# A change to a kernel

A Trainium2 kernel in raw Bass. Each change is traced through the code before it is run; then its result is given, and at the end why.

## The inputs

From the reference program:

~~~python
kernel_name = 'mk_gnn_ffn_d1_gnn_r8_297c6f'
~~~

The reference program's inputs, by name, type and shape:

~~~text
x: float32 [12500, 256]
src: int32 [200000]
dst: int32 [200000]
edge_weight: float32 [200000]
L0_gnn_weight: float32 [256, 256]
L0_gnn_b: float32 [256]
L0_ffn_gamma: float32 [256]
L0_ffn_beta: float32 [256]
L0_ffn_Wr: float32 [256, 8]
L0_ffn_br: float32 [8]
L0_ffn_W1: float32 [8, 256, 512]
L0_ffn_b1: float32 [8, 512]
L0_ffn_W2: float32 [8, 512, 256]
L0_ffn_b2: float32 [8, 256]
~~~

## The kernel

This version passes the check below. Parts that the changes do not touch are left out, as marked.

~~~python
from contextlib import ExitStack
import concourse.bass as bass
from concourse import mybir
F32 = mybir.dt.float32
I32 = mybir.dt.int32
U32 = mybir.dt.uint32
BF16 = mybir.dt.bfloat16
F16 = mybir.dt.float16
ALU = mybir.AluOpType
ACT = mybir.ActivationFunctionType
AX_X = mybir.AxisListType.X
P = 128
NODES, D = 12500, 256
EDGES = 200000
EXPERTS, HID = 8, 512
EPS = 1e-5
NT = -(-NODES // P)
TAIL = NODES - (NT - 1) * P
KD, KH = D // P, HID // P
# ... lines 20 to 24 left out
BINS = NT + 1
# ... lines 26 to 29 left out
SLOTT = STEPS * PER
NSLOT = SLOTT * P
FAR = 1 << 20
BEYOND = float(1 << 25)
EROWS = 2 * P
NE = (2 * NODES + EXPERTS * (EROWS - 1)) // EROWS
NE += NE % 2
FILLS = 16
ECAP = (-(-NODES // EROWS) + 1) * EROWS
ZERO_AT = EXPERTS * ECAP
LANES = 7
# ... lines 41 to 46 stand in the diff
    return i * len(steps) + steps.index(name) + 1
def rounds(eng, n, body):
    body(0)
    with eng.Fori(1, n - 1) as i:
        body(i)
    body(n - 1)
def is_first(i):
    return isinstance(i, int) and i == 0
def is_last(i, n):
    return isinstance(i, int) and i == n - 1
# ... lines 57 to 59 left out
POS = ("int", "row", "col", "addr", "rec")
RT_DVE = ("stats", "aggr", "rstd", "scaled", "xn")
# ... lines 62 to 77 stand in the diff
        def sem(name):
            return ctx.enter_context(nc.semaphore(name))
        def sem2(name):
            return [sem(f"{name}{i}") for i in range(2)]
        acc = sb("acc", [P, NT, D])
        flat = acc[:, :, :].rearrange("p t d -> p (t d)")
        wsize = EXPERTS * KD * HID // 2
        w1h, w1l = (flat[:, k * wsize:(k + 1) * wsize].bitcast(F16)
                    .rearrange("p (e k n) -> p e k n", e=EXPERTS, k=KD) for k in range(2))
        w2h, w2l = (flat[:, k * wsize:(k + 1) * wsize].bitcast(F16)
# ... lines 88 to 96 stand in the diff
        src_sb, dst_sb = (flat[:, k * COLS:(k + 1) * COLS].bitcast(I32) for k in range(2))
        ew_sb = flat[:, 2 * COLS:3 * COLS]
        ramp_i = flat[:, 3 * COLS:3 * COLS + SLOTT].bitcast(I32)
        late = recs_f.rearrange("p t w -> p (t w)")
        y_rt = late[:, 0:2 * LANES * D].rearrange("p (b s n) -> p b s n", b=2, s=LANES)
        xnT_rt = late[:, 2 * LANES * D:3 * LANES * D].rearrange("p (s n) -> p s n", s=LANES)
        stats_at = 3 * LANES * D
        mv_x1 = late[:, stats_at:stats_at + 2 * NT].rearrange("p (t w) -> p t w", w=2)
        std_x1, rstd_x1, shift_x1 = (late[:, stats_at + k * NT:stats_at + (k + 1) * NT] for k in range(2, 5))
        ended = late[0:1, stats_at:stats_at + NE * EXPERTS].rearrange("p (j e) -> p j e", e=EXPERTS)
# ... lines 107 to 117 stand in the diff
        onesf = sb("onesf", [P, P])
        ident = sb("ident", [P, P])
        ident16 = sb("ident16", [P, P], F16)
# ... lines 121 to 128 left out
        work = sb("work", [P, 4 * KD * HID])
        one_hots = BINS * PER // 2
        hot = work[:, 0:2 * one_hots].bitcast(BF16).rearrange("p (s b c) -> p s b c", s=2, b=BINS)
        numbers = work[:, 2 * one_hots:3 * one_hots].bitcast(BF16).rearrange("p (b c) -> p b c", b=BINS)
        prod = work[:, 3 * one_hots:3 * one_hots + 2 * BINS * GRP].rearrange("p (s b c) -> p s b c", s=2, b=BINS)
# ... lines 134 to 143 stand in the diff
        bintile_i = sb("bintile_i", [P, BINS], I32)
        bintile = sb("bintile", [P, BINS])
# ... lines 146 to 169 left out
        em8 = sb("em8", [P, EXPERTS])
        b1_rows = sb("b1_rows", [EXPERTS * KH, P])
        b1T = sb("b1T", [P, EXPERTS * KH])
        logits = sb("logits", [P, LANES, EXPERTS])
# ... lines 174 to 192 stand in the diff
        etile = sb("etile", [P, EXPERTS])
        eend = sb("eend", [P, EXPERTS])
# ... lines 195 to 202 stand in the diff
        def counts(b):
            return bank[b][:, 0:NG].rearrange("p (b c) -> p b c", c=GRP)
        def hot_of(sub, gidx):
            return hot[:, sub, :, GRP * gidx:GRP * gidx + GRP]
        s_src, s_edge, s_par = sem("s_src"), sem("s_edge"), sem("s_par")
# ... lines 208 to 213 stand in the diff
        s_mid, s_base, s_based, s_colT, s_ends, s_tbl = (sem(n) for n in (
            "s_mid", "s_base", "s_based", "s_colT", "s_ends", "s_tbl"))
        s_rank, s_read, s_count, s_red, s_pos = (sem(n) for n in (
            "s_rank", "s_read", "s_count", "s_red", "s_pos"))
        s_scat = sem2("s_scat")
        s_xin, s_ln_dve, s_ln_act, s_ln_pe, s_hst = (sem2(n) for n in (
            "s_xin", "s_ln_dve", "s_ln_act", "s_ln_pe", "s_hst"))
        s_recin = sem2("s_recin")
        s_row = [sem(f"s_row{k}") for k in range(PER)]
        s_pick, s_sum, s_acc = sem("s_pick"), sem("s_sum"), sem("s_acc")
        s_rt_dve, s_rt_act, s_rtT_pe, s_rtT_act, s_lg_pe, s_x1st = (sem(n) for n in (
# ... lines 225 to 240 stand in the diff
            eng.sem_inc(s_held[which], 1)
        def loads(eng, ap, top):
            return nc.values_load_multi_w_load_instructions(
                ap, engines=(eng.engine,), min_val=0, max_val=top, skip_runtime_bounds_check_because="a table of the program's own")[1]
# ... lines 245 to 250 left out
        def _(sp):
# ... lines 252 to 264 left out
            sp.wait_ge(s_zero, 2)
            part = SLOTT // FILLS
            grid = edges_sorted.rearrange("(p t) w -> p t w", p=P)
# ... lines 268 to 274 stand in the diff
                    n = TAIL if is_last(i, NP_) and sub else P
                    if not is_first(i):
                        sp.wait_ge(s_ln_dve[sub], done(LN_DVE, "norm", i - 1))
                    sp.dma_start(xin[0:n, sub, :], x_rows[bass.ds(t * P, n), :]).then_inc(s_xin[sub], 16)
                for sub in range(2):
                    t = 2 * i + sub
                    sp.wait_ge(s_ln_act[sub], done(LN_ACT, "h", i))
                    sp.dma_start(h_rows[bass.ds(t * P, P), :], h_out[:, sub, :]).then_inc(s_hst[sub], 16)
# ... lines 283 to 285 left out
            def sorted_step(i):
                for sub in range(2):
                    step = 2 * i + sub
                    if not is_first(i):
                        sp.wait_ge(s_sum, PER * (step - 1))
# ... lines 291 to 315 stand in the diff
            def expert_step(i):
# ... lines 317 to 346 stand in the diff
            g.iota(ramp_i, [[1, SLOTT]], base=0, channel_multiplier=0).then_inc(s_const, 1)
            g.iota(numbers[:, :, :], [[1, BINS], [0, PER]], base=0, channel_multiplier=0,
                   allow_small_or_imprecise_dtypes=True).then_inc(s_numbers, 1)
# ... lines 350 to 354 left out
            g.affine_select(out=tri[:, :], in_=tri[:, :], compare_op=ALU.is_gt, fill=0.0, base=0,
                            pattern=[[1, P]], channel_multiplier=-1).then_inc(s_const, 1)
            g.affine_select(out=rest[:, :], in_=rest[:, :], compare_op=ALU.is_ge, fill=0.0, base=0,
                            pattern=[[-1, P]], channel_multiplier=1).then_inc(s_const, 1)
            g.affine_select(out=ident[:, :], in_=ident[:, :], compare_op=ALU.not_equal, fill=1.0, base=0,
# ... lines 360 to 366 stand in the diff
                    held(pool, "pool", s_pos, done(POS, "rec", 2 * i + sub))
                    for k in range(PER):
                        pool.indirect_dma_start(
                            out=edges_sorted[:, :],
                            out_offset=bass.IndirectOffsetOnAxis(ap=addr[:, sub, k:k + 1], axis=0),
                            in_=rec_out[:, sub, k, :], in_offset=None,
                            bounds_check=NSLOT - 1, oob_is_err=False).then_inc(s_scat[sub], 16)
            rounds(pool, NP_, scatter_step)
            pool.wait_ge(s_cleared, 2)
            for sub in range(2):
                pool.wait_ge(s_hst[sub], 16 * NP_)
            def gather_step(i):
                for sub in range(2):
                    step = 2 * i + sub
                    held(pool, "pool", s_recin[sub], 16 * (i + 1))
                    for k in range(PER):
                        if k % 4 == 0 and not (is_first(i) and sub == 0):
                            held(pool, "pool", s_sum, PER * step - PER + k + 4)
                        pool.indirect_dma_start(
                            out=rows[:, k, :], out_offset=None, in_=h_rows[:, :],
                            in_offset=bass.IndirectOffsetOnAxis(ap=rec_in[:, sub, k, 0:1], axis=0),
                            bounds_check=NODES - 1, oob_is_err=False).then_inc(s_row[k], 16)
            rounds(pool, STEPS // 2, gather_step)
            def dispatch_turns(i):
# ... lines 391 to 419 stand in the diff
            pe.wait_ge(s_made, 7)
            pe.wait_ge(s_const, 9)
            def hist_step(i):
                for sub in range(2):
                    pe.wait_ge(s_hot, 2 * i + sub + 1)
                    for gidx in range(GRPS):
                        last = mm(counts(gidx % 2), ones[:, :], hot_of(sub, gidx),
                                  start=is_first(i) and sub == 0 and gidx < 2,
                                  stop=is_last(i, NP_) and sub == 1 and gidx >= GRPS - 2, skip_group_check=True)
                    last.then_inc(s_hist, 1)
            rounds(pe, NP_, hist_step)
            pe.wait_ge(s_ends, 1)
            mm(bank[2][0:NT, 0:1], binend[0:1, 0:NT], onesf[0:1, 0:1], start=True, stop=True).then_inc(s_colT, 1)
# ... lines 433 to 436 left out
            pe.wait_ge(s_past, 1)
# ... lines 438 to 442 left out
            def rank(t, sub, gidx):
                if gidx == 0:
                    pe.wait_ge(s_hot, t + (NT + 1))
# ... lines 446 to 451 left out
            def ln_T(i, sub):
                pe.wait_ge(s_ln_dve[sub], done(LN_DVE, "norm", i))
                for k in range(KD):
                    last = nc.tensor.transpose(bank[2 + sub][:, k * P:(k + 1) * P],
                                               normed[:, sub, k * P:(k + 1) * P], ident[:, :])
                last.then_inc(s_ln_pe[sub], 1)
            def ln_h(i, sub):
                pe.wait_ge(s_ln_act[sub], done(LN_ACT, "nT", i))
                for k in range(KD):
                    last = mm(bank[4 + sub][:, 0:D], normedT[:, sub, k * P:(k + 1) * P], gw_sb[:, k, :],
# ... lines 462 to 542 left out
            def expert_step(i):
                exp = loads(pe, tile_expert[0:1, bass.ds(2 * i, 2)], EXPERTS - 1)
                for sub in range(2):
                    xT = ex_xT[:, sub, :].rearrange("p (w k n) -> p w k n", w=2, k=KD)
                    pe.wait_ge(s_exT_act[sub], i + 1)
                    for c in range(KH):
                        for k in range(KD):
                            w = [t[:, bass.ds(exp[sub], 1), k, c * P:(c + 1) * P].rearrange("p a n -> p (a n)")
                                 for t in (w1h, w1l)]
                            last = pairs_mm(bank[4 * sub + 1 + c // 2][:, c % 2 * EROWS:(c % 2 + 1) * EROWS],
# ... lines 553 to 557 left out
                for sub in range(2):
                    pe.wait_ge(s_ex_dve[sub], done(EX_DVE, "low_b", i))
                    for h in range(2):
                        for c in range(KH):
# ... lines 562 to 564 left out
                            last = pairs_mm(bank[4 * sub + 3][:, h * D:(h + 1) * D],
# ... lines 566 to 570 left out
        def _(act):
# ... lines 572 to 615 left out
            def y_of(turn, b):
                for k in range(LANES):
                    at = LANES * turn + k
# ... lines 619 to 624 stand in the diff
                    turn = 2 * i + b
                    act.wait_ge(s_rt_dve, done(RT_DVE, "aggr", turn))
                    a.activation(std_rt[:, :], mv_rt[:, :, 1], ACT.Sqrt, bias=eps[:, 0:1]).then_inc(s_rt_act, 1)
                    if not (is_last(i, TURNS // 2) and b):
# ... lines 629 to 634 stand in the diff
                    a.copy(pairs[:, b, :, 0:D], y_rt[:, b]).then_inc(s_rt_act, 1)
                    for k in range(0, LANES, 2):
                        n = min(2, LANES - k)
                        act.wait_ge(s_rtT_pe, lane_banks * turn + k // 2 + 1)
                        a.copy(xnT_rt[:, k:k + n, :],
# ... lines 640 to 655 stand in the diff
            def take_xT(i):
                for sub in range(2):
                    act.wait_ge(s_exT_pe[sub], i + 1)
                    a.copy(ex_xT[:, sub, :], bank[4 * sub][:, :].bitcast(F16)).then_inc(s_exT_act[sub], 1)
            take_xT(0)
            def expert_step(i):
                exp = loads(act, tile_expert[0:1, bass.ds(2 * i, 2)], EXPERTS - 1)
                for sub in range(2):
                    for half in range(2):
                        held(act, "act", s_ex_pe[sub], done(EX_PE, ("up_a", "up_b")[half], i))
                        for c in range(2 * half, 2 * half + 2):
                            last = a.activation(ex_h[:, sub, c * EROWS:(c + 1) * EROWS],
# ... lines 668 to 670 left out
                        last.then_inc(s_ex_act[sub], 1)
# ... lines 672 to 675 left out
        def _(dve):
            v = nc.vector
            link_count = [0]
            def link(ins, s=s_mid):
                link_count[0] += 1
                ins.then_inc(s, 1)
                dve.wait_ge(s, link_count[0])
            v.memset(src_sb[:, :], NT * P).then_inc(s_made, 1)
# ... lines 684 to 688 left out
            v.memset(xin[:, :, :], 0.0).then_inc(s_made, 1)
            v.memset(chosen[:, :, :], 0.0)
# ... lines 691 to 696 stand in the diff
            link(v.tensor_scalar(ramp_i[:, 0:COLS], src_sb[:, :], 7, None, ALU.arith_shift_right))
# ... lines 698 to 705 left out
            link(v.tensor_scalar(em8[:, :], ramp[:, 0:EXPERTS], float(EXPERTS), None, ALU.subtract))
            dve.wait_ge(s_const, 9)
# ... lines 708 to 714 stand in the diff
            def hist_step(i):
                for sub in range(2):
                    if not is_first(i):
# ... lines 718 to 720 left out
            dve.wait_ge(s_hist, NT)
# ... lines 722 to 738 left out
            v.tensor_scalar(past[0:NT, :], ramp[0:NT, :], endcol[0:NT, 0:1], None, ALU.is_ge).then_inc(s_past, 1)
            quarter = SLOTT // 4
            for q in range(4):
                dve.wait_ge(s_tbl, 4)
                v.tensor_scalar(tile_bin[0:1, q * quarter:(q + 1) * quarter], bank[3 + q][0:1, 0:quarter],
                                float(NT - 1), None, ALU.min).then_inc(s_tbl, 1)
# ... lines 745 to 823 left out
            def stats_turn(i):
                for k in range(LANES):
                    last = v.bn_stats(stats_rt[:, k, :], acc[:, bass.ds(LANES * i + k, 1), :]
                                      .rearrange("p a d -> p (a d)"))
                last.then_inc(s_stats, 1)
                held(dve, "dve", s_stats, 3 * i + 1)
                for k in range(LANES):
                    last = v.bn_aggr(mv_rt[:, k, :], stats_rt[:, k, :])
                last.then_inc(s_stats, 1)
                dve.wait_ge(s_stats, 3 * i + 2)
                v.tensor_copy(mv_x1[:, bass.ds(LANES * i, LANES), :], mv_rt[:, :, :]).then_inc(s_stats, 1)
            rounds(dve, TURNS, stats_turn)
            dve.wait_ge(s_stats, 3 * TURNS)
# ... lines 837 to 840 left out
            v.scalar_tensor_tensor(out=shift_x1[:, :], in0=mv_x1[:, :, 0], scalar=-1.0, in1=rstd_x1[:, :],
                                   op0=ALU.mult, op1=ALU.mult).then_inc(s_scale, 1)
            def over_experts(ap):
                return ap.unsqueeze(2).broadcast_to([P, LANES, EXPERTS])
            def over_lanes(ap):
                return ap.unsqueeze(1).broadcast_to([P, LANES, EXPERTS])
            def low_parts(turn, b):
                dve.wait_ge(s_rt_act, done(RT_ACT, "high", turn))
                v.tensor_tensor(pairs[:, b, :, D:HL], y_rt[:, b], pairs[:, b, :, 0:D], ALU.subtract).then_inc(s_low, 1)
            def top_two(turn, last_turn):
                def top(name, ins):
                    ins.then_inc(s_top, 1)
                    dve.wait_ge(s_top, done(TOP, name, turn))
                def largest(c, values):
                    n = c + 1
# ... lines 856 to 863 stand in the diff
                    logits[:, :, :], bank[4][:, 0:LANES * EXPERTS].rearrange("p (t e) -> p t e", e=EXPERTS),
                    over_lanes(br_sb[:, :]), ALU.add))
# ... lines 866 to 869 left out
                if last_turn:
                    v.tensor_scalar(hots[:, :, LANES - 1, :], hots[:, :, LANES - 1, :], valid[:, 0:1], None,
# ... lines 872 to 880 stand in the diff
                    dve.wait_ge(s_place, done(PLACE, name, turn))
                dve.wait_ge(s_prefix, turn + 1)
                counted = bank[5][:, 0:(LANES + 1) * EXPERTS].rearrange("p (t e) -> p t e", e=EXPERTS)
                place("slot", v.tensor_tensor(slot[:, :, :], counted[:, 0:LANES, :], over_lanes(taken[:, :]), ALU.add))
                v.tensor_tensor(taken[:, :], taken[:, :], counted[:, LANES, :], ALU.add).then_inc(s_place, 1)
                place("own", v.tensor_tensor(own[:, :, :, :], hots[:, :, :, :],
                                             slot[:, :, :].unsqueeze(1).broadcast_to([P, 2, LANES, EXPERTS]), ALU.mult))
                place("sum", v.tensor_reduce(own_slot[:, :, :], own[:, :, :, :], AX_X, ALU.add))
# ... lines 889 to 895 stand in the diff
                    v.scalar_tensor_tensor(out=low[:, e].rearrange("p k n -> p (k n)"), in0=w_in[:, e % 2, n, :],
                                           scalar=WSCALE, in1=high[:, e].rearrange("p k n -> p (k n)"),
                                           op0=ALU.mult, op1=ALU.subtract).then_inc(s_wlow, 1)
            def router_turns(i):
                for b in range(2):
                    turn = 2 * i + b
                    first_turn = is_first(i) and b == 0
                    def lanes(one):
                        for k in range(LANES):
                            last = one(k)
                        last.then_inc(s_rt_dve, 1)
                    def stats_of(k):
                        dve.wait_ge(s_y, LANES * turn + k + 1)
# ... lines 909 to 915 left out
                    dve.wait_ge(s_rt_act, done(RT_ACT, "std", turn))
                    v.reciprocal(rstd_rt[:, :], std_rt[:, :]).then_inc(s_rt_dve, 1)
                    dve.wait_ge(s_rt_dve, done(RT_DVE, "rstd", turn))
# ... lines 919 to 921 left out
                    dve.wait_ge(s_rt_dve, done(RT_DVE, "scaled", turn))
# ... lines 923 to 940 left out
            router_turns(TURNS // 2 - 1)
            low_parts(TURNS - 1, 1)
            for e in range(2, 4):
# ... lines 944 to 950 stand in the diff
            link(v.tensor_scalar(count[:, :], count[:, :], float(EROWS - 1), None, ALU.add))
# ... lines 952 to 962 left out
            link(v.tensor_reduce(tile_sum[:, :], ended, AX_X, ALU.add))
            link(v.tensor_tensor(tile_sum[:, :], tile_sum[:, :], steps, ALU.add))
            link(v.tensor_scalar(tile_block[:, :], tile_sum[:, :], float(ZERO_AT // EROWS), None, ALU.min))
# ... lines 966 to 989 stand in the diff
                        dve.wait_ge(s_ex_act[sub], done(EX_ACT, ("gelu_a", "gelu_b")[half], i))
                        v.tensor_copy(ex_hh[:, sub, part], ex_h[:, sub, part]).then_inc(s_ex_dve[sub], 1)
                        dve.wait_ge(s_ex_dve[sub], done(EX_DVE, ("high_a", "high_b")[half], i))
                        v.tensor_tensor(ex_hl[:, sub, part], ex_h[:, sub, part], ex_hh[:, sub, part],
# ... lines 994 to 1032 stand in the diff
    import numpy as _np
    import concourse.bacc as _bacc
# ... lines 1035 to 1046 left out
~~~

## The check

Each version is built for the chip and then run in the instruction-level simulator with its race detector on. The run must end, and the outputs must be finite and agree with the reference within bounds. A version can fail by a data race, a semaphore race, a deadlock, NaN or inf, wrong values, a read of memory that it has not written, or a refusal by the build. The simulator fills memory that was never written with NaN and refuses most reads of bytes that still belong to an earlier tile.

## Change 1, to the kernel above

~~~diff
--- before.py
+++ after.py
@@ -41,6 +41,8 @@
 TURNS = NT // LANES
 assert TURNS * LANES == NT and TURNS % 2 == 0
 HL = 2 * D
+NOTE = 4
+ROW = HL // 2 + NOTE
 WSCALE = 64.0
 HUGE = 3.0e38
 def done(steps, name, i):
@@ -62,16 +64,15 @@
 RT_ACT = ("std", "high")
 TOP = ("logits", "max1", "equal1", "number1", "first1", "hot1", "masked",
        "max2", "equal2", "number2", "first2", "hot2", "chosen")
-PLACE = ("slot", "taken", "own", "sum", "int", "keep")
+PLACE = ("slot", "taken", "own", "sum", "int")
+GATES = ("node", "next", "first", "total", "gate1", "gate2")
 EX_PE = ("up_a", "up_b", "down")
 EX_ACT = ("gelu_a", "gelu_b")
-EX_DVE = ("high_a", "low_a", "high_b", "low_b", "y")
+EX_DVE = ("high_a", "low_a", "high_b", "low_b", "y", "gated")
 def gnn_moe(nc, x, src, dst, edge_weight, gw, gb, gamma, beta, wr, br, w1, b1, w2, b2, out):
     h_rows = nc.dram_tensor("h_rows", (NT * P, D), F32).ap()
     edges_sorted = nc.dram_tensor("edges_sorted", (NSLOT, 4), I32).ap()
-    x1_rows = nc.dram_tensor("x1_rows", (NT * P, D), F32).ap()
-    expert_in = nc.dram_tensor("expert_in", (ZERO_AT + EROWS, HL), F16).ap()
-    expert_out = nc.dram_tensor("expert_out", (NE * EROWS, D), F32).ap()
+    expert_in = nc.dram_tensor("expert_in", (ZERO_AT + EROWS, ROW), I32).ap()
     with ExitStack() as ctx:
         def sb(name, shape, dt=F32):
             return ctx.enter_context(nc.sbuf_tensor(name, shape, dt))
@@ -88,9 +89,6 @@
                     .rearrange("p (e k n) -> p e k n", e=EXPERTS, k=KH) for k in range(2, 4))
         b2_sb = flat[:, 4 * wsize:4 * wsize + EXPERTS * D].rearrange("p (e n) -> p e n", e=EXPERTS)
         assert 4 * wsize + EXPERTS * D <= NT * D
-        csize = 2 * LANES * D
-        got1, got2, x1_in, summed = (flat[:, k * csize:(k + 1) * csize]
-                                     .rearrange("p (b s n) -> p b s n", b=2, s=LANES) for k in range(4))
         recs = sb("recs", [P, COLS, 4], I32)
         recs_f = recs[:, :, :].bitcast(F32)
         bins16 = sb("bins16", [P, COLS], BF16)
@@ -107,11 +105,15 @@
         ex_xT = late[:, 0:4 * EROWS].bitcast(F16).rearrange("p (s n) -> p s n", s=2)
         ex_hh, ex_hl = (late[:, 4 * EROWS * (1 + k):4 * EROWS * (2 + k)].bitcast(F16)
                         .rearrange("p (s n) -> p s n", s=2) for k in range(2))
+        ex_row = late[:, 12 * EROWS:12 * EROWS + 4 * ROW].rearrange("p (s h n) -> p s h n", s=2, h=2)
+        ex_words, ex_x = (late[:, 12 * EROWS:12 * EROWS + 4 * ROW].bitcast(dt)
+                          .rearrange("p (s h n) -> p s h n", s=2, h=2) for dt in (I32, F16))
+        assert 12 * EROWS + 4 * ROW <= stats_at
         fill = sb("fill", [P, SLOTT // FILLS, 4], I32)
         fill_f = fill[:, :, :].bitcast(F32)
         ramp = sb("ramp", [P, SLOTT])
         past = sb("past", [P, SLOTT], BF16)
-        zeros = sb("zeros", [P, EROWS // P * HL], F16)
+        empty = sb("empty", [P, EROWS // P, ROW], I32)
         tri = sb("tri", [P, P], BF16)
         rest = sb("rest", [P, P], BF16)
         ones = sb("ones", [P, P], BF16)
@@ -134,10 +136,11 @@
         w_in = work[:, :].rearrange("p (b w n) -> p b w n", b=2, w=2)
         rows = sb("rows", [P, PER, D])
         rows_flat = rows[:, :, :].rearrange("p k d -> p (k d)")
-        pairs = rows_flat[:, 0:2 * LANES * D].bitcast(F16).rearrange("p (b s n) -> p b s n", b=2, s=LANES)
+        pairs = rows_flat[:, 0:2 * LANES * ROW].bitcast(F16).rearrange("p (b s n) -> p b s n", b=2, s=LANES)
+        notes = rows_flat[:, 0:2 * LANES * ROW].rearrange("p (b s n) -> p b s n", b=2, s=LANES)[:, :, :, D:ROW]
+        row_words = rows_flat[:, 0:2 * LANES * ROW].bitcast(I32).rearrange("p (b s n) -> p b s n", b=2, s=LANES)
         ex_h = rows_flat[:, 0:8 * EROWS].rearrange("p (s n) -> p s n", s=2)
         ex_y = rows_flat[:, 8 * EROWS:12 * EROWS].rearrange("p (s h n) -> p s h n", s=2, h=2)
-        ex_x = rows_flat[:, 12 * EROWS:16 * EROWS].bitcast(F16).rearrange("p (s h n) -> p s h n", s=2, h=2)
         totals, base = (rows_flat[:, k * CHAINS * BINS:(k + 1) * CHAINS * BINS]
                         .rearrange("p (c b) -> p c b", c=CHAINS) for k in range(2))
         binsum = sb("binsum", [P, BINS])
@@ -174,19 +177,21 @@
         masked = sb("masked", [P, LANES, EXPERTS])
         hots = sb("hots", [P, 2, LANES, EXPERTS])
         vals = sb("vals", [P, 2, LANES])
-        first = sb("first", [P, LANES])
+        first = sb("first", [P, 2, LANES])
+        node = sb("node", [P, LANES])
         chosen = sb("chosen", [P, LANES + 1, EXPERTS], BF16)
         slot = sb("slot", [P, LANES, EXPERTS])
         own = sb("own", [P, 2, LANES, EXPERTS])
         own_slot = sb("own_slot", [P, 2, LANES])
         taken = sb("taken", [P, EXPERTS])
         taken_i = sb("taken_i", [1, EXPERTS], I32)
-        slots_f = sb("slots_f", [P, 2, NT])
-        part = sb("part", [P, 2, NT])
-        near = sb("near", [P, 2, NT])
-        slots = sb("slots", [P, 2, NT], I32)
         slot_st = sb("slot_st", [P, 2, 2, LANES], I32)
-        gate = sb("gate", [P, NT, 2])
+        note = sb("note", [P, 2, 2, NOTE])
+        is_top = sb("is_top", [P, 2, 2])
+        gate_top = sb("gate_top", [P, 2, 2])
+        gate_second = sb("gate_second", [P, 2, 2])
+        gate = sb("gate", [P, 2, 2])
+        node_st = sb("node_st", [P, 2, 2], I32)
         gap = sb("gap", [P, EXPERTS])
         count = sb("count", [P, EXPERTS])
         etile_i = sb("etile_i", [P, EXPERTS], I32)
@@ -195,8 +200,9 @@
         tile_sum = sb("tile_sum", [1, NE])
         tile_expert = sb("tile_expert", [1, NE], I32)
         tile_block = sb("tile_block", [1, NE], I32)
-        dn = sb("dn", [P, NT])
-        den = sb("den", [P, NT])
+        less = sb("less", [P, LANES])
+        ratio = sb("ratio", [P, LANES])
+        total = sb("total", [P, LANES])
         bank = [ctx.enter_context(nc.psum_tensor(f"bank{i}", [P, 512], F32)) for i in range(8)]
         NG = GRP * BINS
         assert NG <= 512
@@ -208,6 +214,8 @@
         s_const, s_made, s_recs = sem("s_const"), sem("s_made"), sem("s_recs")
         s_fill, s_zero, s_zeroed = sem("s_fill"), sem("s_zero"), sem("s_zeroed")
         s_stats, s_scale, s_stdx = sem("s_stats"), sem("s_scale"), sem("s_stdx")
+        s_gates, s_note, s_pass = sem("s_gates"), sem2("s_note"), sem("s_pass")
+        s_less, s_ratio = sem("s_less"), sem("s_ratio")
         s_top, s_place, s_prefix, s_valid, s_tail = (sem(n) for n in (
             "s_top", "s_place", "s_prefix", "s_valid", "s_tail"))
         s_hot, s_hist = sem("s_hot"), sem("s_hist")
@@ -225,16 +233,14 @@
             "s_rt_dve", "s_rt_act", "s_rtT_pe", "s_rtT_act", "s_lg_pe", "s_x1st"))
         s_y, s_low = sem("s_y"), sem("s_low")
         s_b1, s_b1T, s_b1c, s_b2 = sem("s_b1"), sem("s_b1T"), sem("s_b1c"), sem("s_b2")
-        s_exp, s_past, s_etab = sem("s_exp"), sem("s_past"), sem("s_etab")
+        s_past, s_etab = sem("s_past"), sem("s_etab")
         s_disp = sem2("s_disp")
         s_win, s_whigh, s_wlow = sem2("s_win"), sem("s_whigh"), sem("s_wlow")
         s_exin, s_ex_pe, s_ex_act, s_ex_dve, s_exst = (
             sem2("s_exin"), sem2("s_ex_pe"), sem2("s_ex_act"), sem2("s_ex_dve"), sem2("s_exst"))
         s_exT_pe, s_exT_act = sem2("s_exT_pe"), sem2("s_exT_act")
-        s_cx, s_cidx, s_cg, s_cdve, s_out = (sem2(n) for n in (
-            "s_cx", "s_cidx", "s_cg", "s_cdve", "s_out"))
         s_numbers = sem("s_numbers")
-        s_gate, s_cleared = sem("s_gate"), sem("s_cleared")
+        s_cleared = sem("s_cleared")
         s_held = {n: sem(f"s_held_{n}") for n in ("pool", "act", "dve")}
         def held(eng, which, s, value):
             eng.wait_ge(s, value)
@@ -268,7 +274,7 @@
             for k in range(FILLS):
                 sp.dma_start(grid[:, k * part:(k + 1) * part, :], fill[:, :, :]).then_inc(s_fill, 16)
             sp.dma_start(expert_in[ZERO_AT:ZERO_AT + EROWS, :].rearrange("(p t) d -> p (t d)", p=P),
-                         zeros[:, :]).then_inc(s_zeroed, 16)
+                         empty[:, :, :].rearrange("p t d -> p (t d)")).then_inc(s_zeroed, 16)
             def node_tile(i):
                 for sub in range(2):
                     t = 2 * i + sub
@@ -291,25 +297,26 @@
                     sp.dma_start(rec_in[:, sub, :, :],
                                  grid[:, bass.ds(step * PER, PER), :]).then_inc(s_recin[sub], 16)
             rounds(sp, STEPS // 2, sorted_step)
-            x1_grid = x1_rows.rearrange("(t p) d -> p t d", p=P)
+            out_grid = out[0:(NT - 1) * P, :].rearrange("(t p) d -> p t d", p=P)
             sp.wait_ge(s_acc, SLOTT)
             for k in range(LANES):
-                sp.dma_start(x1_grid[:, k * TURNS:(k + 1) * TURNS, :],
-                             acc[:, k * TURNS:(k + 1) * TURNS, :]).then_inc(s_x1st, 16)
+                n = min(TURNS, NT - 1 - k * TURNS)
+                sp.dma_start(out_grid[:, k * TURNS:k * TURNS + n, :],
+                             acc[:, k * TURNS:k * TURNS + n, :]).then_inc(s_x1st, 16)
+            sp.dma_start(out[(NT - 1) * P:NODES, :], acc[0:TAIL, NT - 1, :]).then_inc(s_x1st, 16)
             sp.wait_ge(s_tail, 1)
             tails = loads(sp, taken_i[0:1, :], ZERO_AT - EROWS)
             for e in range(EXPERTS):
                 sp.dma_start(expert_in[bass.ds(tails[e], EROWS), :].rearrange("(p t) d -> p (t d)", p=P),
-                             zeros[:, :]).then_inc(s_zeroed, 16)
+                             empty[:, :, :].rearrange("p t d -> p (t d)")).then_inc(s_zeroed, 16)
             for b in range(2):
                 sp.wait_ge(s_disp[b], 32 * LANES * (TURNS // 2))
             sp.wait_ge(s_zeroed, 16 * (EXPERTS + 1))
             sp.wait_ge(s_etab, 1)
             in_grid = expert_in.rearrange("(t h p) d -> p t h d", p=P, h=2)
-            out_grid = expert_out.rearrange("(t p) d -> p t d", p=P)
             def load_rows(i, sub):
                 block_at = loads(sp, tile_block[0:1, bass.ds(2 * i + sub, 1)], ZERO_AT // EROWS)[0]
-                sp.dma_start(ex_x[:, sub], in_grid[:, bass.ds(block_at, 1), :, :]
+                sp.dma_start(ex_words[:, sub], in_grid[:, bass.ds(block_at, 1), :, :]
                              .rearrange("p a h d -> p (a h) d")).then_inc(s_exin[sub], 16)
             for sub in range(2):
                 load_rows(0, sub)
@@ -317,30 +324,9 @@
                 if not is_last(i, NE // 2):
                     for sub in range(2):
                         sp.wait_ge(s_exT_pe[sub], i + 1)
+                        sp.wait_ge(s_note[sub], i + 1)
                         load_rows(i + 1, sub)
-                for sub in range(2):
-                    sp.wait_ge(s_ex_dve[sub], done(EX_DVE, "y", i))
-                    sp.dma_start(out_grid[:, bass.ds(2 * (2 * i + sub), 2), :], ex_y[:, sub])\
-                        .then_inc(s_exst[sub], 16)
             rounds(sp, NE // 2, expert_step)
-            for sub in range(2):
-                sp.wait_ge(s_exst[sub], 16 * (NE // 2))
-            out_full = out[0:(NT - 1) * P, :].rearrange("(t p) d -> p t d", p=P)
-            def combine_turns(i):
-                for b in range(2):
-                    if not is_first(i):
-                        sp.wait_ge(s_cdve[b], 2 * LANES * i)
-                    sp.dma_start(x1_in[:, b], x1_grid[:, bass.ds(LANES * (2 * i + b), LANES), :])\
-                        .then_inc(s_cx[b], 16)
-                for b in range(2):
-                    n = LANES - 1 if is_last(i, TURNS // 2) and b else LANES
-                    sp.wait_ge(s_cdve[b], 2 * LANES * (i + 1))
-                    sp.dma_start(out_full[:, bass.ds(LANES * (2 * i + b), n), :], summed[:, b, 0:n, :])\
-                        .then_inc(s_out[b], 16)
-            rounds(sp, TURNS // 2, combine_turns)
-            sp.dma_start(out[(NT - 1) * P:NODES, :], summed[0:TAIL, 1, LANES - 1, :]).then_inc(s_out[1], 16)
-            sp.wait_ge(s_out[0], 16 * (TURNS // 2))
-            sp.wait_ge(s_out[1], 16 * (TURNS // 2) + 16)
         @block.gpsimd
         def _(pool):
             g = nc.gpsimd
@@ -360,7 +346,8 @@
                             pattern=[[-1, P]], channel_multiplier=1).then_inc(s_const, 1)
             g.affine_select(out=valid[:, :], in_=valid[:, :], compare_op=ALU.is_ge, fill=0.0, base=TAIL - 1,
                             pattern=[[0, 1]], channel_multiplier=-1).then_inc(s_const, 1)
-            g.memset(zeros[:, :], 0.0).then_inc(s_zero, 1)
+            g.iota(node[:, :], [[P, LANES]], base=0, channel_multiplier=1,
+                   allow_small_or_imprecise_dtypes=True).then_inc(s_numbers, 1)
             pool.wait_ge(s_fill, 16 * FILLS)
             def scatter_step(i):
                 for sub in range(2):
@@ -391,29 +378,32 @@
                 for b in range(2):
                     turn = 2 * i + b
                     held(pool, "pool", s_low, turn + 1)
-                    held(pool, "pool", s_place, done(PLACE, "int", turn))
+                    held(pool, "pool", s_gates, done(GATES, "gate2", turn))
                     for k in range(LANES):
                         n = TAIL if is_last(i, TURNS // 2) and b and k == LANES - 1 else P
                         for c in range(2):
                             pool.indirect_dma_start(
                                 out=expert_in[:, :],
                                 out_offset=bass.IndirectOffsetOnAxis(ap=slot_st[0:n, b, c, k:k + 1], axis=0),
-                                in_=pairs[0:n, b, k, :], in_offset=None,
+                                in_=row_words[0:n, b, k, :], in_offset=None,
                                 bounds_check=ZERO_AT - 1, oob_is_err=False).then_inc(s_disp[b], 16)
             rounds(pool, TURNS // 2, dispatch_turns)
+            pool.wait_ge(s_x1st, 16 * (LANES + 1))
+            def add_step(i):
+                for sub in range(2):
+                    held(pool, "pool", s_ex_dve[sub], done(EX_DVE, "gated", i))
+                    if sub:
+                        held(pool, "pool", s_exst[0], 32 * (i + 1))
+                    elif not is_first(i):
+                        held(pool, "pool", s_exst[1], 32 * i)
+                    for h in range(2):
+                        pool.indirect_dma_start(
+                            out=out[:, :], out_offset=bass.IndirectOffsetOnAxis(ap=node_st[:, sub, h:h + 1], axis=0),
+                            in_=ex_y[:, sub, h, :], in_offset=None, compute_op=ALU.add,
+                            bounds_check=NODES - 1, oob_is_err=False).then_inc(s_exst[sub], 16)
+            rounds(pool, NE // 2, add_step)
             for sub in range(2):
-                pool.wait_ge(s_exst[sub], 16 * (NE // 2))
-            def fetch_turns(i):
-                for b in range(2):
-                    held(pool, "pool", s_cidx[b], i + 1)
-                    for k in range(LANES):
-                        n = TAIL if is_last(i, TURNS // 2) and b and k == LANES - 1 else P
-                        for c, got in enumerate((got1, got2)):
-                            pool.indirect_dma_start(
-                                out=got[0:n, b, k, :], out_offset=None, in_=expert_out[:, :],
-                                in_offset=bass.IndirectOffsetOnAxis(ap=slot_st[0:n, b, c, k:k + 1], axis=0),
-                                bounds_check=NE * EROWS - 1, oob_is_err=False).then_inc(s_cg[b], 16)
-            rounds(pool, TURNS // 2, fetch_turns)
+                pool.wait_ge(s_exst[sub], 32 * (NE // 2))
         @block.tensor
         def _(pe):
             mm = nc.tensor.matmul
@@ -619,6 +609,9 @@
                     a.activation(y_rt[:, b, k, :], acc[:, bass.ds(at, 1), :].rearrange("p a d -> p (a d)"),
                                  ACT.Identity, bias=shift_x1[:, bass.ds(at, 1)],
                                  scale=rstd_x1[:, bass.ds(at, 1)]).then_inc(s_y, 1)
+            def ratio_of(turn):
+                act.wait_ge(s_less, turn + 1)
+                a.activation(ratio[:, :], less[:, :], ACT.Exp).then_inc(s_ratio, 1)
             y_of(0, 0)
             def router_turns(i):
                 for b in range(2):
@@ -629,6 +622,8 @@
                         if not (is_first(i) and b == 0):
                             held(act, "act", s_low, turn)
                         y_of(turn + 1, 1 - b)
+                    if not (is_first(i) and b == 0):
+                        ratio_of(turn - 1)
                     if not is_first(i):
                         held(act, "act", s_disp[b], 32 * LANES * i)
                     act.wait_ge(s_rt_dve, done(RT_DVE, "xn", turn))
@@ -640,16 +635,15 @@
                                bank[k // 2][:, 0:n * D].rearrange("p (s n) -> p s n", s=n)).then_inc(s_rtT_act, 1)
                     if is_last(i, TURNS // 2):
                         if b == 0:
-                            act.wait_ge(s_x1st, 16 * LANES)
+                            act.wait_ge(s_x1st, 16 * (LANES + 1))
                             act.wait_ge(s_y, LANES * 2 * i)
                             act.dma_start(b2_sb, b2.partition_broadcast(P)).then_inc(s_b2, 16)
                         for e in range(2 * b, 2 * b + 2):
                             next_weights(e)
             rounds(act, TURNS // 2, router_turns)
+            ratio_of(TURNS - 1)
             for e in range(4, EXPERTS):
                 next_weights(e)
-            act.wait_ge(s_exp, 1)
-            a.activation(den[:, :], dn[:, :], ACT.Exp).then_inc(s_exp, 1)
             act.wait_ge(s_etab, 1)
             act.wait_ge(s_wlow, 2 * EXPERTS)
             act.wait_ge(s_b1c, 1)
@@ -691,6 +685,8 @@
             link(v.memset(fill[:, :, :], 0))
             v.memset(fill_f[:, :, 1], 2.0 * P)
             v.memset(fill[:, :, 0], FAR).then_inc(s_zero, 1)
+            link(v.memset(empty[:, :, :], 0))
+            v.memset(empty[:, :, :].bitcast(F32)[:, :, D:D + 1], float(FAR)).then_inc(s_zero, 1)
             dve.wait_ge(s_const, 1)
             link(v.tensor_copy(ramp[:, :], ramp_i))
             dve.wait_ge(s_src, 32)
@@ -708,7 +704,7 @@
             link(v.tensor_copy(ident16[:, :], ident[:, :]))
             v.sem_inc(s_cleared, 1)
             dve.wait_ge(s_par, 16 * 6)
-            dve.wait_ge(s_numbers, 1)
+            dve.wait_ge(s_numbers, 2)
             def one_hot(t, sub):
                 cols = bins16[:, bass.ds(PER * t, PER)].unsqueeze(1).broadcast_to([P, BINS, PER])
                 v.tensor_tensor(hot[:, sub, :, :], numbers[:, :, :], cols, ALU.is_equal).then_inc(s_hot, 1)
@@ -856,8 +852,8 @@
                     top(f"max{n}", v.tensor_reduce(vals[:, c, :], values, AX_X, ALU.max))
                     top(f"equal{n}", v.tensor_tensor(hots[:, c], values, over_experts(vals[:, c, :]), ALU.is_equal))
                     top(f"number{n}", v.tensor_tensor(hots[:, c], hots[:, c], over_lanes(em8[:, :]), ALU.mult))
-                    top(f"first{n}", v.tensor_reduce(first[:, :], hots[:, c], AX_X, ALU.min))
-                    top(f"hot{n}", v.tensor_tensor(hots[:, c], over_lanes(em8[:, :]), over_experts(first[:, :]),
+                    top(f"first{n}", v.tensor_reduce(first[:, c, :], hots[:, c], AX_X, ALU.min))
+                    top(f"hot{n}", v.tensor_tensor(hots[:, c], over_lanes(em8[:, :]), over_experts(first[:, c, :]),
                                                    ALU.is_equal))
                 dve.wait_ge(s_lg_pe, turn + 1)
                 top("logits", v.tensor_tensor(
@@ -872,9 +868,7 @@
                                     ALU.mult).then_inc(s_valid, 1)
                     dve.wait_ge(s_valid, 1)
                 v.tensor_tensor(chosen[:, 0:LANES, :], hots[:, 0], hots[:, 1], ALU.add).then_inc(s_top, 1)
-                less = v.tensor_tensor(dn[:, bass.ds(LANES * turn, LANES)], vals[:, 1, :], vals[:, 0, :], ALU.subtract)
-                if last_turn:
-                    less.then_inc(s_exp, 1)
+                v.tensor_tensor(less[:, :], vals[:, 1, :], vals[:, 0, :], ALU.subtract).then_inc(s_less, 1)
             def places(turn, b, earlier):
                 def place(name, ins):
                     ins.then_inc(s_place, 1)
@@ -889,7 +883,15 @@
                 if earlier is not None:
                     held(dve, "dve", s_disp[b], 32 * LANES * earlier)
                 v.tensor_copy(slot_st[:, b], own_slot[:, :, :]).then_inc(s_place, 1)
-                v.tensor_copy(slots_f[:, :, bass.ds(LANES * turn, LANES)], own_slot[:, :, :]).then_inc(s_place, 1)
+                v.tensor_copy(notes[:, b, :, 0], node[:, :]).then_inc(s_gates, 1)
+                v.tensor_scalar(node[:, :], node[:, :], float(LANES * P), None, ALU.add).then_inc(s_gates, 1)
+                v.tensor_copy(notes[:, b, :, 1], first[:, 0, :]).then_inc(s_gates, 1)
+                dve.wait_ge(s_ratio, turn + 1)
+                v.tensor_scalar(total[:, :], ratio[:, :], 1.0, None, ALU.add).then_inc(s_gates, 1)
+                dve.wait_ge(s_gates, done(GATES, "total", turn))
+                v.reciprocal(notes[:, b, :, 2], total[:, :]).then_inc(s_gates, 1)
+                dve.wait_ge(s_gates, done(GATES, "gate1", turn))
+                v.tensor_tensor(notes[:, b, :, 3], notes[:, b, :, 2], ratio[:, :], ALU.mult).then_inc(s_gates, 1)
             def low_weights(e):
                 for n, (high, low) in enumerate(((w1h, w1l), (w2h, w2l))):
                     dve.wait_ge(s_whigh, 2 * e + n + 1)
@@ -944,7 +946,7 @@
                 low_weights(e)
             top_two(TURNS - 1, True)
             places(TURNS - 1, 1, TURNS // 2 - 1)
-            dve.wait_ge(s_place, done(PLACE, "keep", TURNS - 1))
+            dve.wait_ge(s_place, done(PLACE, "int", TURNS - 1))
             v.tensor_copy(taken_i[:, :], taken[0:1, :]).then_inc(s_tail, 1)
             link(v.tensor_scalar(gap[:, :], em8[:, :], float(EXPERTS), float(ECAP), ALU.add, ALU.mult))
             link(v.tensor_tensor(count[:, :], taken[:, :], gap[:, :], ALU.subtract))
@@ -966,24 +968,23 @@
             v.sem_inc(s_etab, 1)
             for e in range(4, EXPERTS):
                 low_weights(e)
-            link(v.tensor_scalar(gap[:, :], gap[:, :], -float(EROWS), None, ALU.mult))
-            link(v.tensor_copy(near[:, :, :], slots_f[:, :, :]))
-            for e in range(1, EXPERTS):
-                link(v.tensor_scalar(part[:, :, :], slots_f[:, :, :], float(e * ECAP), gap[:, e - 1:e],
-                                     ALU.is_ge, ALU.mult))
-                link(v.tensor_tensor(near[:, :, :], near[:, :, :], part[:, :, :], ALU.add))
-            link(v.tensor_copy(slots[:, :, :], near[:, :, :]))
-            dve.wait_ge(s_exp, 2)
-            link(v.tensor_scalar(dn[:, :], den[:, :], 1.0, None, ALU.add))
-            link(v.reciprocal(gate[:, :, 0], dn[:, :]))
-            v.tensor_tensor(gate[:, :, 1], gate[:, :, 0], den[:, :], ALU.mult).then_inc(s_gate, 1)
-            def stage_slots(turn, b):
-                return v.tensor_copy(slot_st[:, b], slots[:, :, bass.ds(LANES * turn, LANES)])
             dve.wait_ge(s_wlow, 2 * EXPERTS)
             dve.wait_ge(s_b2, 16)
             dve.wait_ge(s_etab, 1)
             def expert_step(i):
                 exp = loads(dve, tile_expert[0:1, bass.ds(2 * i, 2)], EXPERTS - 1)
+                for sub in range(2):
+                    dve.wait_ge(s_exin[sub], 16 * (i + 1))
+                    v.tensor_copy(note[:, sub], ex_row[:, sub, :, D:ROW]).then_inc(s_note[sub], 1)
+                    dve.wait_ge(s_note[sub], i + 1)
+                    v.tensor_scalar(is_top[:, sub, :], note[:, sub, :, 1], em8[:, bass.ds(exp[sub], 1)], None,
+                                    ALU.is_equal).then_inc(s_pass, 1)
+                dve.wait_ge(s_pass, 4 * i + 2)
+                v.tensor_tensor(gate_top[:, :, :], is_top[:, :, :], note[:, :, :, 2], ALU.mult).then_inc(s_pass, 1)
+                v.scalar_tensor_tensor(out=gate_second[:, :, :], in0=is_top[:, :, :], scalar=1.0, in1=note[:, :, :, 3],
+                                       op0=ALU.subtract, op1=ALU.mult).then_inc(s_pass, 1)
+                dve.wait_ge(s_pass, 4 * i + 4)
+                v.tensor_tensor(gate[:, :, :], gate_top[:, :, :], gate_second[:, :, :], ALU.subtract)
                 for sub in range(2):
                     for half in range(2):
                         part = slice(half * 2 * EROWS, (half + 1) * 2 * EROWS)
@@ -994,39 +995,19 @@
                                         ALU.subtract).then_inc(s_ex_dve[sub], 1)
                 for sub in range(2):
                     if not is_first(i):
-                        dve.wait_ge(s_exst[sub], 16 * i)
+                        held(dve, "dve", s_exst[sub], 32 * i)
                     dve.wait_ge(s_ex_pe[sub], done(EX_PE, "down", i))
                     v.scalar_tensor_tensor(
                         out=ex_y[:, sub], in0=bank[4 * sub + 3][:, :].rearrange("p (h n) -> p h n", h=2),
                         scalar=1.0 / WSCALE, in1=b2_sb[:, bass.ds(exp[sub], 1), :].broadcast_to([P, 2, D]),
                         op0=ALU.mult, op1=ALU.add).then_inc(s_ex_dve[sub], 1)
+                    v.tensor_copy(node_st[:, sub, :], note[:, sub, :, 0])
+                    dve.wait_ge(s_ex_dve[sub], done(EX_DVE, "y", i))
+                    for h in range(2):
+                        last = v.tensor_scalar(ex_y[:, sub, h, :], ex_y[:, sub, h, :], gate[:, sub, h:h + 1], None,
+                                               ALU.mult)
+                    last.then_inc(s_ex_dve[sub], 1)
             rounds(dve, NE // 2, expert_step)
-            dve.wait_ge(s_gate, 1)
-            for b in range(2):
-                dve.wait_ge(s_disp[b], 32 * LANES * (TURNS // 2))
-                stage_slots(b, b).then_inc(s_cidx[b], 1)
-            def combine_turns(i):
-                for b in range(2):
-                    turn = 2 * i + b
-                    n = LANES * i
-                    dve.wait_ge(s_cx[b], 16 * (i + 1))
-                    dve.wait_ge(s_cg[b], 32 * LANES * (i + 1))
-                    if not is_first(i):
-                        dve.wait_ge(s_out[b], 16 * i)
-                    for k in range(LANES):
-                        v.scalar_tensor_tensor(out=x1_in[:, b, k, :], in0=got1[:, b, k, :],
-                                               scalar=gate[:, bass.ds(LANES * turn + k, 1), 0],
-                                               in1=x1_in[:, b, k, :], op0=ALU.mult, op1=ALU.add)\
-                            .then_inc(s_cdve[b], 1)
-                    dve.wait_ge(s_cdve[b], 2 * n + LANES)
-                    for k in range(LANES):
-                        v.scalar_tensor_tensor(out=summed[:, b, k, :], in0=got2[:, b, k, :],
-                                               scalar=gate[:, bass.ds(LANES * turn + k, 1), 1],
-                                               in1=x1_in[:, b, k, :], op0=ALU.mult, op1=ALU.add)\
-                            .then_inc(s_cdve[b], 1)
-                    if not is_last(i, TURNS // 2):
-                        stage_slots(turn + 2, b).then_inc(s_cidx[b], 1)
-            rounds(dve, TURNS // 2, combine_turns)
 _INS = ['x', 'src', 'dst', 'edge_weight', 'L0_gnn_weight', 'L0_gnn_b', 'L0_ffn_gamma', 'L0_ffn_beta',
         'L0_ffn_Wr', 'L0_ffn_br', 'L0_ffn_W1', 'L0_ffn_b1', 'L0_ffn_W2', 'L0_ffn_b2']
 def kernel(**inputs):
~~~

### Trace

1. Hunks in order.
 - Constants: NOTE=4, ROW=260; PLACE has 5 names, GATES 6, EX_DVE 6.
 - DRAM: x1_rows and expert_out go; expert_in becomes I32 rows of 260 words.
 - SBUF: got/summed views go. ex_row/ex_words/ex_x move into `late`, `empty` replaces `zeros`, and `notes`/`row_words` overlay `rows`. Small gate tiles replace slots_f, part, near, slots, dn, den.
 - Semaphores: s_gates, s_note, s_pass, s_less, s_ratio come; combine semaphores go.
 - SP: x1 goes straight to `out`, padding comes from `empty`, loads also wait s_note, and the combine goes.
 - Pool: iota `node`, dispatch of whole rows, `add_step` accumulating into `out`.
 - ACT: `ratio_of` per turn. DVE: `empty` memsets, notes, expert gates, `node_st`, gated y.

2. Space and overlays. `empty` is 2080 B against 2048 B for `zeros`. Four NT-wide slot tiles (3136 B), the old gate (784 B) and dn/den (784 B) leave, and the newcomers take a few hundred bytes, so usage falls. Pairs end at word 2*7*260=3640, and ex_x used to end at 16*256=4096 in the same `rows`, so they fit. ex_row covers late words 3072 to 4112, below stats_at=5376 and above ex_hl, which ends at 3072.

3. Does loading ex_words overwrite live y_rt (0..3584) or xnT_rt (3584..5376)? SP waits both s_disp and s_etab. Dispatch waits s_low, so y_rt was read. s_etab follows the last top_two, which waited s_lg_pe, so xnT_rt was read. The region is free.

4. Who fills `empty` before SP reads it? `link(v.memset(empty...0))`, then the float FAR memset at column 256 with s_zero += 1. The fill memset gives the other 1. SP waits s_zero 2, the number that pool and DVE supplied before. Closed.

5. Store of x1: NT=98, TURNS=14, TAIL=84. For k=0, n=min(14,97)=14; for k=6, n=min(14,97-84)=13, ending at tile 97. The extra DMA writes rows 12416..12499. That makes 8 DMAs, and both ACT and pool wait 16*8=128. Weights therefore do not overwrite acc before it is stored, and no add starts before the plain stores land.

6. Node numbers: the iota gives p+128k, and each turn adds 896, so turn 13 lane 6 starts at 12416, matching tile 97. DVE waits s_numbers 2, which only the two iotas raise. The update of node is read a turn later; the wait for "total" (6t+4) passes after "next" (6t+2) on the same engine, so it is finished.

7. Gate chain. Increments per turn are node, next, first, total, gate1, gate2: six, as GATES says. At turn 0 the wait before reciprocal is 4 and before gate2 is 5; at turn 13 they are 82 and 83. Pool waits 84. slot_st is written earlier on DVE, and a later DVE completion is what pool observes. notes[b] is rewritten only after the held s_disp[b].

8. Are `less` and `ratio` reused too soon? ACT waits s_less turn+1. DVE waits s_ratio turn+1 in places, before the next top_two writes less. The next ratio needs the next less, which is issued after gate2 read the old ratio. Both directions are ordered.

9. Can ratio_of deadlock? At turn t ACT waits aggr(t), then s_low t, then less(t-1), then xn(t). less(t-1) needs logits(t-1), whose xnT copies ACT made in turn t-1. DVE's places(t-1) needs ratio(t-1); a cycle arises if places(t-1) precedes aggr(t), or if DVE waits for ACT's later work before top_two(t-1). Those DVE lines (909 to 940) are left out, so printed lines show no cycle. At the end, DVE does low_weights 2,3 and then top_two(13), and ACT does next_weights 2,3 before ratio_of(13), so the orders agree. Weights 4 to 7 follow on both sides.

10. PLACE without "keep": slot, taken, own, sum, int make five increments, and the last wait is 5*14=70. Matched.

11. Row contents. Halves 0..511 are the pair and words 256..259 the note; row_words sends all 260 words, all written. In padding rows the note is (FAR,0,0,0). FAR=1048576 exceeds NODES-1 and oob_is_err is False, so they are dropped. Each expert's rounded block is covered by its 256-row tail write, and the spare block by the first `empty` DMA. No unwritten row is read.

12. Expert step on DVE. s_exin[sub] is waited at 16(i+1), and load i+1 needs s_note i+1, so the note is not overwritten under the copy. s_pass rises four per step: waits 4i+2 and 4i+4 give 2,4 at i=0 and 210,212 at i=52. em8 holds e-8, `first` holds the same encoding, and exp is 0..7, so equality marks the top expert. gate = top*g1 - (top-1)*g2: g1 when top, else g2. In padding, 0.

13. `gate` carries no increment and is later a pointer scalar, the stale case in the VectorE page of the Trainium skill. Between them stand the ex_hh copies with waits on s_ex_dve, issued after gate. The hazard does not reach the read. node_st has no increment either, but "gated" follows it on DVE and pool waits for that; two multiplies come between.

14. Reuse of ex_y and node_st: DVE holds s_exst[sub] at 32i before writing. Pool posts two DMAs of 16 per sub per step, so 32i is exactly all earlier ones, and the next pair cannot start before "gated" of step i. The final wait is 32*53=1696.

15. Accumulation. The DMA page warns that accumulates on the same bytes in flight lose updates. A node sits in two experts, thus in different blocks. Sub 1 waits s_exst[0] at 32(i+1); sub 0 waits s_exst[1] at 32i. Blocks are serialised. Within a block h=0 and h=1 fly together, yet both belong to one expert, where a node has one slot; the rows are disjoint. SWDGE is the legal issuer of accumulates. A detector treating the indirect target as all of `out` could object, but the passing scatters into edges_sorted also fly together; that their case differs by the add leaves a small risk.

16. Load/PE cycle: load i+1 needs note(i), which needs load i and DVE's step i-1, which needs PE down(i-1), earlier in PE order. No loop.

17. Weighing: no fault is certain. The riskiest access is the accumulating scatter into `out`, closed by `held(pool, "pool", s_exst[0], 32 * (i + 1))` and its partner plus the s_x1st wait. The remaining doubts are the unseen DVE placement in step 9 and the pair of h adds. A pass is forecast.

Verdict before the run: it passes the check (chance of passing: 79 in 100).

### Result

The version passed the check.

## Why change 1 passed

A near version failed with a data race:

~~~text
RaceCondition: Single-core race (core 0)
READ(node) without proper synchronization with prior op WRITE(node) which is Pool instruction #16, but this READ is only synchronized with Pool instructions through #15.
Prior Instruction I-341 :  PL Iota out=[dt.int32@node_set:[[7, 128], [1, 7]]] pattern=[[128, 7]] base=0 channel_multiplier=1  update:S[s_numbers]++1
Current Instruction I-6568 : DVE TensorCopy out=[dt.int32@rows_set+256:[[4096, 128], [260, 7]]] in=[dt.int32@node_set:[[7, 128], [1, 7]]]  update:S[s_gates]++1
~~~

From that version to this one (the hunks that bear on the fault; 12 others are left out):

~~~diff
--- before.py
+++ after.py
@@ -701,5 +705,5 @@
             v.sem_inc(s_cleared, 1)
             dve.wait_ge(s_par, 16 * 6)
-            dve.wait_ge(s_numbers, 1)
+            dve.wait_ge(s_numbers, 2)
             def one_hot(t, sub):
                 cols = bins16[:, bass.ds(PER * t, PER)].unsqueeze(1).broadcast_to([P, BINS, PER])
~~~

The place most easily broken is the new `node` buffer. Pool writes it with an iota that raises `s_numbers`, and DVE reads it much later in `v.tensor_copy(notes[:, b, :, 0], node[:, :])`. The same semaphore already counts the iota of `numbers`, so a wait for 1 covers only that first iota. `dve.wait_ge(s_numbers, 2)` covers both. No other increment of `s_numbers` is printed, so both iotas must have completed.

The near version kept `dve.wait_ge(s_numbers, 1)`. Its message names exactly this pair: the write is Pool instruction #16, `I-341`, and the read is the DVE TensorCopy `I-6568`, synchronized only through #15. Instruction #15 is likely the `affine_select` on `valid` just before it, which the wait for `s_const` 9 covers. The 12 other hunks between the versions are left out. The message shows that the near version held `node` as int32 where this one holds floats, and a change of type orders nothing.

The deciding rule comes from the message and the code: where a wait on the semaphore that the producer increments is what orders the read, it must reach the count that includes the producer's own increment. The GPSIMD page of the Trainium skill agrees that waiting on the producer's completion semaphore orders it.

The other large risk, accumulating into `out`, is kept in order by `pool.wait_ge(s_x1st, 16 * (LANES + 1))` and the alternating `s_exst` waits. The two adds of one block touch different nodes.

The trace in hindsight. Step 6 decided it: it counts both iotas against the wait for 2. Steps 14 and 15 close the accumulate.

One false step: step 9, "Those DVE lines (909 to 940) are left out". The waits for "std", "rstd" and "scaled" and the reciprocal inside that range are printed. The order of `places` and `top_two` is indeed unprinted, so step 9 rested on left-out lines, and step 16's PE order partly did too.

The pass settles, for the simulator, the deadlock doubt of step 9 and step 15's doubt about two indirect adds in flight. Behaviour on a chip was not run.

To carry over. When a new producer increments a semaphore that already has a waiter, check that the wait value before the new buffer's first read counts the new producer's increment as well.
